# A change to a kernel

A Trainium2 kernel in raw Bass. Each change is traced through the code before it is run; then its result is given, and at the end why.

## The inputs

The reference program's inputs, by name, type and shape:

~~~text
x: float32 [32, 56, 256]
ctx_512: float32 [32, 1500, 64]
L0_attn_Wq: float32 [256, 256]
L0_attn_Wk: float32 [256, 256]
L0_attn_Wv: float32 [256, 256]
L0_attn_Wp: float32 [256, 256]
L0_xattn_Wq: float32 [2048, 256]
L0_xattn_w_kc_q: float32 [16, 128, 192]
L0_xattn_w_kc_kv: float32 [16, 128, 64]
L0_xattn_W_qr: float32 [16, 192, 64]
L0_xattn_W_kr: float32 [16, 64, 64]
L0_xattn_Wo: float32 [256, 2048]
L0_ffn_gate_w: float32 [16, 256]
L0_ffn_w1: float32 [16, 256, 176]
L0_ffn_w2: float32 [16, 176, 256]
L0_ffn_sw1: float32 [1, 256, 176]
L0_ffn_sw2: float32 [1, 176, 256]
L1_attn_ln_q_g: float32 [256]
L1_attn_ln_q_b: float32 [256]
L1_attn_Wq: float32 [256, 256]
L1_attn_bq: float32 [256]
L1_attn_ln_kv_g: float32 [256]
L1_attn_ln_kv_b: float32 [256]
L1_attn_Wkv: float32 [256, 512]
L1_attn_bkv: float32 [512]
L1_attn_ln_h_g: float32 [16]
L1_attn_ln_h_b: float32 [16]
L1_attn_Wo: float32 [256, 256]
L1_attn_bo: float32 [256]
L1_xattn_Wq: float32 [256, 256]
L1_xattn_Wkv_expand: float32 [512, 64]
L1_xattn_Wout: float32 [256, 256]
L1_ffn_Wr: float32 [256, 7]
L1_ffn_br: float32 [7]
L1_ffn_gate_bias: float32 [7]
L1_ffn_Wup: float32 [7, 256, 256]
L1_ffn_bup: float32 [7, 256]
L1_ffn_Wgate: float32 [7, 256, 256]
L1_ffn_bgate: float32 [7, 256]
L1_ffn_Wdown: float32 [7, 256, 256]
L1_ffn_bdown: float32 [7, 256]
L1_ffn_Wsu: float32 [256, 256]
L1_ffn_bsu: float32 [256]
L1_ffn_Wsg: float32 [256, 256]
L1_ffn_bsg: float32 [256]
L1_ffn_Wsd: float32 [256, 256]
L1_ffn_bsd: float32 [256]
~~~

## The kernel

This version passes the check below. Parts that the changes do not touch are left out, as marked.

~~~python
from contextlib import ExitStack
import numpy as np
import concourse.bass as bass
from concourse import mybir
ALU = mybir.AluOpType
ACT = mybir.ActivationFunctionType
F32 = mybir.dt.float32
F16 = mybir.dt.float16
BF16 = mybir.dt.bfloat16
I32 = mybir.dt.int32
AX_X = mybir.AxisListType.X
P = 128
B, T, D = 32, 56, 256
H, HD = 16, 16
# ... lines 15 to 22 left out
KD, DCQ = 128, 192
# ... lines 24 to 64 left out
def live(i, n=NT):
    return not isinstance(i, int) or 0 <= i < n
# ... lines 67 to 78 left out
def setup(nc, ctx, t):
# ... lines 80 to 84 left out
    k["id16"] = sb("id16", [P, P], F16)
    k["hmask"] = sb("hmask", [P, 8])
    k["ps"] = ctx.enter_context(nc.psum_tensor("banks", [P, 8, 512], F32))
# ... lines 88 to 99 left out
    x, id32, id16 = k["x"], k["id32"], k["id16"]
    src = t["x"].rearrange("(t two) q d -> two q t d", two=2)
    with nc.Block() as block:
# ... lines 103 to 111 left out
        def _(dve):
            nc.vector.memset(k["ps"][:], 0.0)
            dve.wait_ge(loaded_id, 16)
            nc.vector.tensor_copy(id16[:], id32[:])
# ... lines 116 to 354 left out
class CausalWeights:
    current = None
    NLOAD = 16 * (5 + 2)
    def __init__(self, nc, t, whole):
# ... lines 359 to 362 left out
        self.wq, self.wkv, self.wo = sb("wq", [P, 2, D]), sb("wkv", [P, 512]), sb("wo", [P, 2, D])
# ... lines 364 to 371 left out
    def load(self, sp):
# ... lines 373 to 376 left out
        load(self.wq[:], t["cau_wq"].rearrange("(c p) n -> p c n", p=P))
# ... lines 378 to 394 left out
def float_attention(nc, k, t, kind):
    rot = kind == "rot"
    with ExitStack() as ctx:
# ... lines 398 to 402 left out
        x, ps, id32, hmask = k["x"], k["ps"], k["id32"], k["hmask"]
# ... lines 404 to 422 left out
        centered, exp_done, eT_done, eT_made = (
# ... lines 424 to 431 left out
        S = ps[:, 4:6, 0:8 * T].rearrange("p a (h t) -> p a h t", h=8)
# ... lines 433 to 453 left out
        else:
            wq, wkv, ctx56, m4 = (causal_weights.wq, causal_weights.wkv, causal_weights.ctx56,
# ... lines 456 to 468 left out
        with nc.Block() as block:
# ... lines 470 to 536 left out
            def _(act):
# ... lines 538 to 551 left out
                def exponentials(i):
                    act.wait_ge(centered, i + 1)
# ... lines 554 to 657 left out
            def _(pe):
# ... lines 659 to 678 left out
                def scores(i):
                    pe.wait_ge(km_made, 4 * (i + 1))
                    pe.wait_ge(qT_made, i + 1)
                    if started(i - 1):
                        pe.wait_ge(centered, i)
# ... lines 684 to 747 left out
                def head_projection(i):
# ... lines 749 to 752 left out
                    for c in range(2):
                        nc.tensor.matmul(QK[:, 0:D], xT[:, 0, c, :],
                                         in_halves((wqkv[:, c, 0:D] if rot else wq[:, c, :])),
# ... lines 756 to 810 left out
            def _(dve):
# ... lines 812 to 935 left out
                def center(i):
# ... lines 937 to 939 left out
                    nc.vector.tensor_tensor(
                        E4, S, mx[:].rearrange("p (a h) -> p a h", a=2).unsqueeze(3)
                        .broadcast_to([P, 2, 8, T]), ALU.subtract).then_inc(centered, 1)
# ... lines 943 to 1017 left out
def self_attention(nc, k, t, kind, prefetch=None):
# ... lines 1019 to 1022 left out
    with ExitStack() as ctx:
# ... lines 1024 to 1028 left out
        x, ps, id32, id16, hmask = k["x"], k["ps"], k["id32"], k["id16"], k["hmask"]
# ... lines 1030 to 1059 left out
        centered, exp_done, w_made, wT_done, wTs_made = (
# ... lines 1061 to 1069 left out
        S = S2.rearrange("p a (h t) -> p a h t", h=8)
        E4 = E[:].rearrange("p (a h) t -> p a h t", a=2)
        if bit:
            NW = 768
            wraw = sb("wraw", [P, 2, 4, D])
            wq = sb("wq", [P, 2, NW], F16)
# ... lines 1076 to 1092 left out
        elif rot:
            NW = 768
            wq = sb("wq", [P, 2, NW])
# ... lines 1096 to 1109 left out
        else:
            wq = sb("wq", [P, 2, D])
# ... lines 1112 to 1119 left out
        def load_weights(sp):
# ... lines 1121 to 1125 left out
            elif rot:
                load(wq[:], t["rot_wqkv"].rearrange("(c p) n -> p c n", p=P))
# ... lines 1128 to 1134 left out
            else:
                sp.wait_ge(zeroed, 3)
                load(wq[:], t["cau_wq"].rearrange("(c p) n -> p c n", p=P))
# ... lines 1138 to 1178 left out
        def quantise(then, m):
# ... lines 1180 to 1182 left out
            dst = wq[:, :, m * D:(m + 1) * D] if m < 3 else wo[:]
# ... lines 1184 to 1199 left out
        with nc.Block() as block:
# ... lines 1201 to 1290 left out
            def _(act):
# ... lines 1292 to 1315 left out
                def body(i, par):
# ... lines 1317 to 1365 left out
                    if live(i):
                        act.wait_ge(centered, i + 1)
# ... lines 1368 to 1394 left out
                    if live(i - 1) and bit:
                        act.wait_ge(z_done, i)
                        if live(i - 2):
                            act.wait_ge(yo_made, i - 1)
                        nc.scalar.activation(zc[:], Z, ACT.Copy).then_inc(z_used, 1)
                    if live(i):
                        rounds = 2 if bit else 4
                        hp = H // rounds
                        if live(i - 1):
                            act.wait_ge(y_done, i)
                        for c in range(rounds):
                            act.wait_ge(wT_done, i * rounds + (c + 1))
                            bank = ps[:, 6 + c % 2, :]
                            bank = bank.bitcast(F16) if bit else bank
                            nc.scalar.activation(WTs[:, c * hp:(c + 1) * hp, :],
                                                 bank.rearrange("p (h n) -> p h n", h=hp),
                                                 ACT.Copy).then_inc(wTs_made, 1)
                    if causal and live(i + 2):
                        act.wait_ge(proj_done, i + 3)
                        nc.scalar.activation(qk[:].rearrange("p h d -> p (h d)"), PJ[:, 0:512],
                                             ACT.Copy).then_inc(qk_made, 1)
                over_tiles(act, body, 2, tail=1)
                if latent:
                    latent.keep(nc, act, ps[:, 2, :], H + 1)
            @block.tensor
            def _(pe):
                pe.wait_ge(prepared, 2)
                pe.wait_ge(loaded, NLOAD)
                rounds = 2 if bit else 4
                hp = H // rounds
                if not rot:
                    pe.wait_ge(dve_prepared, 1)
                def output_projection(i):
                    pe.wait_ge(yT_made, i + 1)
                    for c in range(NYT):
                        ins = nc.tensor.matmul(Z, yT[:, c, :], wo[:, c, :], start=c == 0,
                                               stop=c == NYT - 1)
                    ins.then_inc(z_done, 1)
                def transposed_weights(i):
                    if live(i):
                        pe.wait_ge(w_made, i + 1)
                        pe.wait_ge(w2_made, i + 1)
                        for c in range(rounds):
                            if c >= 2:
                                pe.wait_ge(wTs_made, i * rounds + (c - 1))
                            bank = ps[:, 6 + c % 2, :]
                            bank = bank.bitcast(F16) if bit else bank
                            for h in range(hp):
                                ins = nc.tensor.transpose(bank[:, h * P:(h + 1) * P],
                                                          W[:, c * hp + h, :], id16[:] if bit else id32[:])
                            ins.then_inc(wT_done, 1)
                def scores(i):
                    if live(i + 1):
                        pe.wait_ge(km_made, 4 * (i + 2))
                        pe.wait_ge(qT_made, i + 2)
                        if live(i):
                            pe.wait_ge(centered, i + 1)
                        pe.sem_inc(s_begun, 1)
                        if causal:
                            for a in range(2):
                                for b in range(2):
                                    nc.tensor.matmul(ps[b * HALF:(b + 1) * HALF, 4 + a, 0:8 * T],
                                                     idb[:, b * HALF:(b + 1) * HALF],
                                                     cmask[:].rearrange("p h t -> p (h t)"),
                                                     start=True, stop=False)
                        for c in range(2):
                            for a in range(2):
                                rows = slice(a * HALF, (a + 1) * HALF)
                                for b in range(2):
                                    ins = nc.tensor.matmul(
                                        ps[b * HALF:(b + 1) * HALF, 4 + a,
                                           c * 4 * T:(c + 1) * 4 * T],
                                        qT[rows, c, b * HALF:(b + 1) * HALF],
                                        Km[rows, c, b, :, :].rearrange("p h t -> p (h t)"),
                                        start=not causal, stop=not causal or c == 1)
                        ins.then_inc(s_done, 1)
                def transposed_heads(i):
                    if live(i + 1):
                        pe.wait_ge(qk_made, i + 2)
                        for c in range(4):
# ... lines 1475 to 1480 stand in the diff
                    if live(i - 1):
                        pe.wait_ge(wTs_made, i * rounds)
                        pe.wait_ge(v_made, i)
                        if live(i - 2):
                            pe.wait_ge(z_used, i - 1)
                        for h in range(H):
                            v = vv[:, (par + 1) % 2, h, :]
                            if bit:
                                for c in range(2):
                                    ins = nc.tensor.matmul(Y[:, h * HD:(h + 1) * HD], WTs[:, h, :],
                                                           v[:, c * HD:(c + 1) * HD],
                                                           start=c == 0, stop=c == 1)
                            else:
                                r, c = 32 * (h % 4), P * (h // 4)
                                ins = nc.tensor.matmul(ps[r:r + 32, 0, c:c + P], v, WTs[:, h, :],
                                                       start=True, stop=True)
                        ins.then_inc(y_done, 1)
                    if live(i + 2):
                        pe.wait_ge(xn_made, i + 3)
                        if causal and live(i + 1):
                            pe.wait_ge(qT_made, i + 2)
                        px = PX[:, 0:P].bitcast(F16) if bit else PX
                        for c in range(2):
                            ins = nc.tensor.transpose(px[:, c * P:(c + 1) * P], xn[:, c * P:(c + 1) * P],
                                                      id16[:] if bit else id32[:])
                        if causal:
                            pe.wait_ge(cs_made, i + 3)
                            ins = nc.tensor.transpose(ps[:, 3, 256:256 + P], cs[:], id32[:])
# ... lines 1509 to 1514 stand in the diff
                            pe.wait_ge(vf_made if bit else v_made, i + 2)
                            if not bit:
# ... lines 1517 to 1522 stand in the diff
                        if latent and live(i):
                            pe.wait_ge(latent.made, latent.kept_by(i))
                        for c in range(2):
                            last = c == 1
                            if bit:
                                nc.tensor.matmul(PJ[:, 0:512], xT[:, 0, c, :], wq[:, c, 0:512],
                                                 start=c == 0, stop=last)
                                ins = nc.tensor.matmul(PJ[:, 512:768], xT[:, 0, c, :], wq[:, c, 512:768],
                                                       start=c == 0, stop=last)
                            elif rot:
                                nc.tensor.matmul(PJ[:, 0:256], xT[:, 0, c, :], in_halves(wq[:, c, 0:256]),
                                                 start=c == 0, stop=last)
                            else:
                                nc.tensor.matmul(PJ[:, 0:256], xT[:, 0, c, :], in_halves(wq[:, c, :]),
                                                 start=c == 0, stop=last)
                        if rot:
                            for lo, hi in ((256, 512), (512, 768)):
                                for c in range(2):
                                    w = wq[:, c, lo:hi]
                                    ins = nc.tensor.matmul(PJ[:, lo:hi], xT[:, 1, c, :],
                                                           in_halves(w) if lo == 256 else w,
                                                           start=c == 0, stop=c == 1)
                        if causal:
                            for lo in (0, 256):
                                w = wkv[:, lo:lo + 256]
                                ins = nc.tensor.matmul(PJ[:, 256 + lo:512 + lo], cT[:],
                                                       w if lo else in_halves(w), start=True,
                                                       stop=True)
                        ins.then_inc(proj_done, 1)
                    if rot:
                        transposed_heads(i)
                    if live(i - 1) and bit:
                        pe.wait_ge(y_made, i)
                        for c in range(2):
                            ins = nc.tensor.transpose(
# ... lines 1558 to 1566 stand in the diff
                        if i == 1:
                            pe.wait_ge(outputs_quantised, 1)
                        body(i, i % 2)
                    latent.products(nc, pe, ps[:, 2, :], H + 1)
                else:
                    over_tiles(pe, body, 2, tail=1)
            @block.vector
            def _(dve):
                s = Steps(dve, own)
                def then(ins):
                    s(ins)
                    s.settle()
                dve.wait_ge(loaded, NLOAD)
                then(nc.vector.tensor_tensor(m4[:], hmask[:, 0:4], hmask[:, 4:8], ALU.add))
                if rot:
                    for u in range(2):
                        then(nc.vector.tensor_copy(
                            bqk[:, u].rearrange("p (q a e) -> p q a e", a=2, q=2),
                            in_halves(brow[:, u * D:(u + 1) * D])))
                    then(nc.vector.tensor_tensor(
                        hgm[:], m4[:].unsqueeze(2).broadcast_to([P, 4, 2]),
                        hgb[:].unsqueeze(1).broadcast_to([P, 4, 2]), ALU.mult))
                dve.sem_inc(m4_made, 1)
                if causal:
                    then(nc.vector.tensor_copy(idb[:], id32[:]))
                    nc.vector.tensor_copy(cmask[:], cmask32[:].unsqueeze(1).broadcast_to([P, 8, T])
                                          ).then_inc(dve_prepared, 1)
                if not rot:
                    dve.wait_ge(dve_prepared, 1)
                dve.wait_ge(prepared, 2)
                def center(i):
                    if bit and (not isinstance(i, int) or i >= 1):
                        dve.wait_ge(e2_made, i)
                    dve.wait_ge(s_done, i + 1)
                    then(nc.vector.tensor_reduce(mx[:].rearrange("p (a h) -> p a h", a=2), S, AX_X,
                                                 ALU.max))
                    if not bit and (not isinstance(i, int) or i >= 1):
                        dve.wait_ge(w2_made, i)
                    nc.vector.tensor_tensor(
                        E4, S, mx[:].rearrange("p (a h) -> p a h", a=2).unsqueeze(3)
                        .broadcast_to([P, 2, 8, T]), ALU.subtract).then_inc(centered, 1)
                def add_output(i):
                    if bit:
                        dve.wait_ge(z_used, i + 1)
                        then(nc.vector.tensor_reduce(ax[:, 0:1], zc[:], AX_X, ALU.max,
                                                     apply_absolute_value=True))
                        then(nc.vector.tensor_tensor(ax[:, 0:1], ax[:, 0:1], sw[:, 3:4], ALU.mult))
                        then(nc.vector.tensor_scalar(ax[:, 1:2], ax[:, 0:1], QEPS, 1.0 / 127, ALU.max,
                                                     ALU.mult))
                        then(nc.vector.reciprocal(ax[:, 2:3], ax[:, 1:2]))
                        then(nc.vector.tensor_tensor(ax[:, 2:3], ax[:, 2:3], sw[:, 3:4], ALU.mult))
                        if not isinstance(i, int) or i >= 1:
                            dve.wait_ge(x_added, i)
                        then(nc.vector.tensor_scalar(yo[:], zc[:], ax[:, 2:3], MAGIC, ALU.mult,
                                                     ALU.add))
                        nc.vector.tensor_scalar(yo[:], yo[:], MAGIC, ax[:, 1:2], ALU.subtract,
                                                ALU.mult).then_inc(yo_made, 1)
                    else:
                        dve.wait_ge(z_done, i + 1)
                        xi = x[:, ds(i, 1), :].rearrange("p o d -> p (o d)")
                        if rot:
                            dve.wait_ge(x_biased, i + 1)
                        nc.vector.tensor_tensor(xi, xi, Z, ALU.add).then_inc(z_used, 1)
                def heads(i, par):
                    dve.wait_ge(proj_done, i + 1)
                    qkf = qk[:].rearrange("p h d -> p (h d)")
                    if bit:
                        pj = PJ.rearrange("p (h d) -> p h d", d=HD)
                        then(nc.vector.tensor_reduce(am[:], pj, AX_X, ALU.max,
                                                     apply_absolute_value=True))
                        then(nc.vector.scalar_tensor_tensor(am[:], am[:], atok[:, par:par + 1], swrow[:],
                                                            ALU.mult, ALU.mult))
                        then(nc.vector.tensor_scalar(dq[:], am[:], QEPS, 1.0 / 127, ALU.max,
                                                     ALU.mult))
                        then(nc.vector.reciprocal(fq[:], dq[:]))
                        then(nc.vector.scalar_tensor_tensor(fq[:], fq[:], atok[:, par:par + 1], swrow[:],
                                                            ALU.mult, ALU.mult))
                        if not isinstance(i, int) or i >= 1:
                            dve.wait_ge(qkT_done, i)
                            dve.wait_ge(v_made, i)
# ... lines 1647 to 1816 left out
    ps, id32, NQ, C3 = k["ps"], k["id32"], 2 * T, KT // 3 * KP
# ... lines 1818 to 1936 left out
class LatentWeights:
    current = None
    def __init__(self, nc, t):
# ... lines 1940 to 1949 left out
        self.kcq, self.wq = sb("kcq", [96, H, 2, P]), sb("wq", [P, H, D])
# ... lines 1951 to 1957 left out
    def load(self, sp):
        self.started = True
        for dst, src in ((self.wqr, "lat_wqr"), (self.wkr, "lat_wkr"), (self.kcq, "lat_kcq"),
                         (self.wq, "lat_wq")):
# ... lines 1962 to 1968 left out
    def products(self, nc, pe, bank, g):
# ... lines 1970 to 1972 left out
        if live(g, H):
            for c in range(2):
                ins = nc.tensor.matmul(
                    bank[0:96, c * DC:(c + 1) * DC],
                    self.wqr[:, g, c * 96:(c + 1) * 96],
                    self.wkr[:, g, :], start=True, stop=True)
        if live(g - 1, H):
            for c in range(2):
                ins = nc.tensor.matmul(
                    bank[:, 2 * DC:3 * DC],
                    self.kcq[:, g - 1, c, :],
                    self.r2[:, c, :], start=c == 0, stop=c == 1)
        if live(g - 2, H):
            for c in range(2):
                ins = nc.tensor.matmul(
                    bank[:, (3 + c) * DC:(4 + c) * DC],
                    self.wq[:, g - 2, c * P:(c + 1) * P],
                    self.g2[:], start=True, stop=True)
        ins.then_inc(self.done, 1)
    def keep(self, nc, act, bank, g):
        act.wait_ge(self.done, g + 1)
        if live(g - 2, H):
            nc.scalar.activation(
                self.A[:, :, ds(g - 2, 1), :].rearrange("p c o d -> p c (o d)"),
                bank[:, 3 * DC:5 * DC].rearrange("p (c d) -> p c d", c=2), ACT.Copy, scale=QSCALE
                ).then_inc(self.made, 1)
        if live(g - 1, H):
            nc.scalar.activation(self.g2[:], bank[:, 2 * DC:3 * DC], ACT.Copy).then_inc(self.made, 1)
        if live(g, H):
            nc.scalar.activation(self.r2[:].rearrange("p c d -> p (c d)"), bank[0:96, 0:2 * DC],
                                 ACT.Copy).then_inc(self.made, 1)
def latent_attention(nc, k, t, weights):
    with ExitStack() as ctx:
# ... lines 2006 to 2009 left out
        x, ps, id32, id16 = k["x"], k["ps"], k["id32"], k["id16"]
# ... lines 2011 to 2054 left out
        with ExitStack() as main:
            def bank(j):
# ... lines 2057 to 2106 left out
            with nc.Block() as block:
# ... lines 2108 to 2272 left out
                def _(act):
# ... lines 2274 to 2279 left out
                    def keep_queries(g):
                        for j in range(8):
# ... lines 2282 to 2284 left out
                            nc.scalar.activation(QT[:, ds(g * GB, GB), 0, j, :], bank(j),
# ... lines 2286 to 2339 left out
                def _(dve):
# ... lines 2341 to 2359 left out
                    def low_queries(g):
                        for j in range(8):
# ... lines 2362 to 2364 left out
                            nc.vector.tensor_tensor(
                                QT[:, ds(g * GB, GB), 1, j, :], bank(j), QT[:, ds(g * GB, GB), 0, j, :],
# ... lines 2367 to 2527 left out
def experts(nc, k, t, layer):
# ... lines 2529 to 2540 left out
    with ExitStack() as ctx:
# ... lines 2542 to 2546 left out
        x, ps, id16 = k["x"], k["ps"], k["id16"]
# ... lines 2548 to 2584 left out
        if gated:
# ... lines 2586 to 2589 left out
            BK = 2 * 32 + NE
# ... lines 2591 to 2653 left out
        with nc.Block() as block:
# ... lines 2655 to 2728 left out
            def _(pe):
# ... lines 2730 to 2740 left out
                for i in range(NT):
# ... lines 2742 to 2744 left out
                    bank = ps[:, i % 2, 0:D].bitcast(F16)
                    for a in range(4):
                        ins = nc.tensor.transpose(bank[:, a * P:(a + 1) * P],
                                                  rows[:, i, a * P:(a + 1) * P], id16[:])
# ... lines 2749 to 2809 left out
                def turn(b):
# ... lines 2811 to 2815 left out
                    bank = ps[:, 6 + b % 2, :].bitcast(F16).rearrange("p (a r) -> p a r", a=4)
                    for h in range(2):
                        for a in range(4):
                            ins = nc.tensor.transpose(bank[:, a, h * P:(h + 1) * P],
                                                      xb[:, b % XB, h, a * P:(a + 1) * P], id16[:])
                    ins.then_inc(xT_done, 1)
                def turn_weights():
                    pe.wait_ge(cwall_made, 1)
                    for r in range(2):
                        bank = ps[0:BK, 6 + r, :].bitcast(F16)
                        for i in range(8):
                            ins = nc.tensor.transpose(bank[:, i * P:(i + 1) * P], cw3[:, 8 * r + i, :],
                                                      id16[:])
# ... lines 2829 to 3204 left out
def laid_out(inp):
# ... lines 3206 to 3234 left out
    wq = a["L0_xattn_Wq"].reshape(H, KD, D)
    o["lat_wq"] = wq.transpose(1, 0, 2)
# ... lines 3237 to 3290 left out
~~~

## The check

Each version is built for the chip and then run in the instruction-level simulator with its race detector on. The run must end, and the outputs must be finite and agree with the reference within bounds. A version can fail by a data race, a semaphore race, a deadlock, NaN or inf, wrong values, a read of memory that it has not written, or a refusal by the build. The simulator fills memory that was never written with NaN and refuses most reads of bytes that still belong to an earlier tile. The race detector takes semaphore waits and drains, with what follows from them, as order. Queue order serves between TensorE's matmuls and transposes, except in the row-tile case below; on another engine it does not order a compute instruction's write after an earlier compute instruction's read, whatever the distance. It also counts as data races, when nothing orders them, two engines on one PSUM bank and 32-partition quadrant, reads included; two matmuls from different row tiles of one tiling mode into one bank and quadrant; and two Pool instructions in which different Q7 cores both read or both write the same 16 partitions, the cores being counted from each operand's start partition. A wait on an engine's compute instruction covers its earlier compute instructions. Most reads of SBUF or PSUM bytes last written under another tensor's name are refused, padding included.

## Change 1, to the kernel above

~~~diff
--- before.py
+++ after.py
@@ -1475,6 +1475,10 @@
                             ins = nc.tensor.transpose(QKT[:, c, :], qk[:, 8 * c:8 * c + 8, :].rearrange(
                                 "p h d -> p (h d)"), id32[:])
                         ins.then_inc(qkT_done, 1)
+                def keep_going(n):
+                    for _ in range(n):
+                        nc.tensor.matmul(ps[:, 2, 320:512], id16[:], wq[:, 0, 0:192], start=True,
+                                         stop=True)
                 def body(i, par):
                     if causal:
                         transposed_heads(i)
@@ -1509,6 +1513,7 @@
                         ins.then_inc(xnT_done, 1)
                     if live(i - 1) and not bit:
                         output_projection(i - 1)
+                    keep_going(3)
                     if live(i + 2):
                         pe.wait_ge(xT_made, (i + 3) * (4 if rot else 2 if causal else 1))
                         if live(i + 1):
@@ -1517,6 +1522,7 @@
                                 pe.wait_ge(y0_made if rot else qk_made, i + 2)
                     if bit:
                         transposed_heads(i)
+                        keep_going(4)
                     if latent and live(i, H + 1):
                         latent.products(nc, pe, ps[:, 2, :], i)
                     if live(i + 2):
@@ -1558,9 +1564,12 @@
                                 Y[:, c * P:(c + 1) * P],
                                 yq[:, 8 * c:8 * c + 8, :].rearrange("p h d -> p (h d)"), id32[:])
                         ins.then_inc(yT_done, 1)
+                        keep_going(4)
                         output_projection(i - 1)
+                    keep_going(8)
                     for part in (scores, transposed_weights) if causal else (transposed_weights, scores):
                         part(i)
+                    keep_going(4)
                 pe.wait_ge(values_quantised, 1)
                 if latent:
                     for i in range(-2, NT + 1):
~~~

### Trace

1. Hunks in order.
- Hunk 1 adds `keep_going(n)`: n matmuls into `ps[:, 2, 320:512]` (bank 2, 192 fp32 columns, all four quadrants), stationary `id16[:]`, moving `wq[:, 0, 0:192]`, `start=True, stop=True`, with no wait and no increment.
- Hunk 2 calls it with 3 after the unquantised output projection.
- Hunk 3 calls it with 4 after `transposed_heads(i)` in the bit kind.
- Hunk 4 calls it with 4 after the `yT_done` transposes, with 8 before scores and weights, and with 4 at the end of the body.

2. Are the operands legal? In the bit kind `wq = sb("wq", [P, 2, NW], F16)` and `id16` is F16. The shapes are K=128, M=128, N=192, and 320+192=512 ends exactly at the bank's edge. In the rot and causal branches `wq` has the default dtype, against an F16 stationary. `float_attention` also has branches for those two kinds, and the lines that call `self_attention` are left out, so only the bit kind is followed here.

3. Are the inputs written in time? `id16` is written in setup by `tensor_copy(id16[:], id32[:])`. `wq` is filled by `quantise`, whose `dst` is `wq[:, :, m * D:(m + 1) * D]` for m < 3. The PE waits `values_quantised` at 1 before the loop. The increment is left out, but the first projection reads the same `wq` columns 0:512 with no further weight wait in the printed loop. No fault shows here.

4. Could `start=True` destroy an open accumulation? It clears the written bits across bank 2. Each projection runs `c` 0 and 1 with no `keep_going` between, and each `latent.products` group closes inside its own call. TensorE matmuls complete in program order, so no group is cut. The columns 320:512 also miss the latent columns if `5 * DC` is at most 320; DC is left out.

5. Who else uses bank 2? `latent.products(nc, pe, ps[:, 2, :], i)` writes it, and ScalarE's `keep` reads it, for example `bank[:, 3 * DC:5 * DC]`. PJ is 768 fp32 columns, written as 0:512 and 512:768, so it covers two banks from a bank's start. Its defining line is left out. The PE waits `latent.made` at `latent.kept_by(i)` just before writing PJ, which fits PJ overlapping bank 2 but does not prove it.

6. Does disjointness of columns help? It does not: the Trainium skill's PSUM page says that two engines on one bank and quadrant collide even at disjoint columns, a TensorE write against a read included. So every `keep_going` must be ordered against each reader of bank 2.

7. First trip, i=-2. `live(0)` holds, so the projection ends with `proj_done` = 1. `live(-3)` is false, so the `y_made` block is skipped. `keep_going(8)` follows at once; `scores(-2)` and `transposed_weights(-2)` do nothing; `keep_going(4)` follows. On VectorE, `heads(0)` passes `proj_done` at 1 and runs `tensor_reduce(am[:], pj, ...)` over PJ. Nothing stands between release and the twelve matmuls. If PJ includes bank 2, TensorE writes it while VectorE reads it.

8. Does the case stand without PJ's placement? Take the latent path at the end. The loop is `range(-2, NT + 1)`. At i=NT `live(i + 2)` is false, so the `latent.made` wait is skipped after `products`. `live(NT - 1)` is true, so `y_made` is awaited, then the transposes run, then `keep_going(4)` and `keep_going(8)` write bank 2. If `live(i, H + 1)` holds there (NT = 16 = H would give g=16), ScalarE's `keep` is released by `latent.done` and reads bank 2, with only the unseen `y_made` chain to hold the matmuls back. A similar gap exists at i=NT-2 and NT-1, where the same guard is skipped.

9. Is there a wait for the earlier trips? For i from 0 to NT-3 the `latent.made` wait orders `keep` before PJ and the later calls. It orders ScalarE's read. It does not order VectorE's reading of PJ released afterwards by `proj_done`. `keep_going` itself holds no wait, so the calls after the projection rely on unrelated ones such as `y_made`.

10. Other places: no semaphore is added or moved, so counts stay and no deadlock arises. The written columns are not read in the printed lines, so values are not the first concern. The forecast is a PSUM bank conflict between unguarded matmuls in bank 2 and readers released by `proj_done` or `latent.done`; the main doubt is the unseen placement of PJ.

Verdict before the run: it fails with a data race (chance of passing: 9 in 100).

### Result

The version failed with a data race.

~~~text
PsumBankConflict: PSUM bank conflict (core 0): DVE READ(banks) and the earlier PE WRITE(banks) both use PSUM bank 2, partitions 0-31, and nothing orders them: the earlier instruction is PE instruction #26 and engine DVE is only synchronized with PE instructions through #14.
Prior Instruction I-657 :  PE Matmult out=[dt.float32@banks_set+1344:[[4096, 128], [1, 192]]] in=[dt.float16@bit_wq_set:[[1536, 128], [1, 192]], dt.float16@id16_set:[[128, 128], [1, 128]]] start_tensor_calc=True stop_tensor_calc=True tile_size=(128, 128) tile_position=(0, 0) 
Current Instruction I-2600 : DVE TensorReduce wait:S[bit_projected]>=1 out=[dt.float32@bit_am_set:[[48, 128], [1, 48]]] in=[dt.float32@banks_set+512:[[4096, 128], [16, 48], [1, 16]]] op=AluOpType.max axis=AxisListType.X apply_absolute_value=True  update:S[bit_dve]++1
~~~

## Trying a fix

Step 7 found it: PE's I-657 writes `banks` at 1344, bank 2 column 320, while DVE's I-2600 reads PJ, 768 columns from 512. PE #26 follows #14, the last one ordered. Bank 6 serves instead, guarded after `transposed_weights`.

~~~diff
--- before.py
+++ after.py
@@ -1478,5 +1478,5 @@
                 def keep_going(n):
                     for _ in range(n):
-                        nc.tensor.matmul(ps[:, 2, 320:512], id16[:], wq[:, 0, 0:192], start=True,
+                        nc.tensor.matmul(ps[:, 6, 320:512], id16[:], wq[:, 0, 0:192], start=True,
                                          stop=True)
                 def body(i, par):
@@ -1570,4 +1570,6 @@
                     for part in (scores, transposed_weights) if causal else (transposed_weights, scores):
                         part(i)
+                    if live(i):
+                        pe.wait_ge(wTs_made, i * rounds + (rounds - 1))
                     keep_going(4)
                 pe.wait_ge(values_quantised, 1)
~~~

The wait on `wTs_made` for `i * rounds` opens bank 6 to the calls before `transposed_weights(i)`, whose transposes overwrite it. The added wait covers ScalarE's last read of bank 6, and the next trip waits for one more anyway, so no deadlock arises. The risks are a left-out user of bank 6 and the trailing uncounted matmuls, which rely on the block's end. Both look unlikely. Chance of passing: 83 in 100.

The patched version passed the check.

The run confirms that bank 6 has no conflicting reader in the tested schedule; the patched version was not run on a chip. The patch cures the fault and drops no call. It gives up only a little freedom: the last four matmuls of a live trip now wait for ScalarE's read of bank 6. The run did not test the moved bank and the added wait separately.

## Why change 1 failed

The rule that decides is per bank and quadrant, whatever the columns, as the check and the Trainium skill's PSUM page state. That page says that such an overlap raises `PSUM_COLLISION` and mostly gives the reader wrong data, so a run on a chip would go wrong too where the two overlap in time. Before the change, the next printed writes to PJ's banks were the next projection and, on the latent path, `latent.products` into bank 2, both behind waits such as `vf_made` and `qk_made`, likely released by PJ's readers.

The trace in hindsight. Step 7 decided it. PJ's placement rested on a left-out line, a doubt that steps 5, 7 and 10 declared; the message settles it.

Step 8 is false in "with only the unseen `y_made` chain to hold the matmuls back": `output_projection(i - 1)` stands between `keep_going(4)` and `keep_going(8)` and waits for `yT_made`, so the eight have that wait as well. Its second fault, `keep` reading bank 2 against these matmuls in the last trips, was not shown by a run; the patched version lacks it, since no `keep_going` call there writes bank 2.

To carry over. When filler matmuls are added to keep TensorE busy, list every read and write that ScalarE or VectorE makes in the PSUM bank and quadrants they write, whatever the columns, and check that a wait or a drain orders each of these accesses either before or after each filler call.
